# A change to a kernel

A Trainium2 kernel in raw Bass. Each change is traced through the code before it is run; then its result is given, and at the end why.

## The inputs

From the reference program:

~~~python
kernel_name = 'mk_sandwich_d2_jaxref_r8_ec12b3'
~~~

The reference program's inputs, by name, type and shape:

~~~text
L0_attn_x: float32 [4, 512, 256]
L0_attn_rms_w: float32 [256]
L0_attn_wq: float32 [256, 256]
L0_attn_bq: float32 [256]
L0_attn_wk: float32 [256, 256]
L0_attn_bk: float32 [256]
L0_attn_wv: float32 [256, 256]
L0_attn_bv: float32 [256]
L0_attn_wo: float32 [256, 256]
L0_attn_bo: float32 [256]
L0_ffn_Wg: float32 [256, 8]
L0_ffn_w1: float32 [8, 256, 1024]
L0_ffn_w2: float32 [8, 1024, 256]
L1_attn_W_qkv: float32 [768, 256]
L1_attn_W_proj: float32 [256, 256]
L1_ffn_gate_w: float32 [8, 256]
L1_ffn_w_gate: float32 [8, 128, 256]
L1_ffn_w_up: float32 [8, 128, 256]
L1_ffn_w_down: float32 [8, 256, 128]
L1_ffn_sh_gate: float32 [256, 256]
L1_ffn_sh_up: float32 [256, 256]
L1_ffn_sh_down: float32 [256, 256]
L1_ffn_se_gate_w: float32 [1, 256]
~~~

## The kernel

This version passes the check below. Parts that the changes do not touch are left out, as marked.

~~~python
from contextlib import ExitStack
import numpy as np
import concourse.bass as bass
from concourse import mybir
F32 = mybir.dt.float32
BF16 = mybir.dt.bfloat16
F32R = mybir.dt.float32r
I32 = mybir.dt.int32
U32 = mybir.dt.uint32
ALU = mybir.AluOpType
ACT = mybir.ActivationFunctionType
AX_X = mybir.AxisListType.X
P = 128
BATCH, SEQ, D = 4, 512, 256
HEADS, HD = 16, 16
# ... lines 16 to 20 left out
GROUPS = 4
HPG = HEADS // GROUPS
STEPS = BATCH * GROUPS
# ... lines 24 to 29 left out
CT = CAP // P
# ... lines 31 to 33 left out
def held(eng, gate, on, value):
    eng.wait_ge(on, value)
    eng.sem_inc(gate, 1)
class Joining:
    def __init__(self, nc, ctx, keep, tag, then_stats=True):
        self.nc, self.keep, self.then_stats = nc, keep, then_stats
        sb = lambda n, shape: ctx.enter_context(nc.sbuf_tensor(f"{tag}_{n}", shape, F32))
        sem = lambda n: ctx.enter_context(nc.semaphore(f"{tag}_{n}"))
# ... lines 42 to 48 left out
    def stats_of(self, src, n0, i):
        ins = self.nc.vector.bn_stats(self.stats[:, i, :],
                                      src[:, bass.ds(n0 + i, 1), :].rearrange("p a d -> p (a d)"))
# ... lines 52 to 109 left out
STACKS = 3
# ... lines 111 to 113 left out
def stack_buffers(sb, rope):
    q_tiles = HPG * (32 if rope else 64) // P
    return {"q_st": [sb(f"q_st{i}", [P, q_tiles, SEQ], F32R) for i in range(STACKS)],
            "k_st": [sb(f"k_st{i}", [P, HPG, SEQ], F32R) for i in range(STACKS)],
            "v": sb("v", [P, 2, TPB, HEADS, VW]), "nm": sb("nm", [P, q_tiles, TPB, P], F32R)}
def need(eng, sem, count):
    if count > 0:
        eng.wait_ge(sem, count)
def max_work(k):
# ... lines 123 to 128 left out
    return [(h, 0, h * P) for h in range(HPG)]
# ... lines 130 to 141 left out
def misc_plan(rope, q_tiles):
    start, done = {}, {}
    def put(name, T, s, done_T, done_s):
        start[name], done[name] = (T, s), (done_T, done_s)
# ... lines 146 to 155 left out
    for b in range(1, BATCH):
        T = (b - 1) * GROUPS
# ... lines 158 to 170 left out
    for b in range(BATCH - 1):
        T = (b + 1) * GROUPS
# ... lines 173 to 196 left out
    for name in sorted(start, key=lambda name: start[name]):
        T, at = start[name]
# ... lines 199 to 203 left out
        done_at.setdefault(done[name], []).append(name)
    return {name: (n % M_BANKS, n // M_BANKS) for n, name in enumerate(order)}, first, final, fills_at, done_at
def attention_phase(nc, keep, w, layer, route, w1=None, w2=None, early=None, stacks=None, wide=None):
    wide = wide or []
    rope = layer == 0
    scale = 2 * float(HD) ** -0.5 if rope else float(D) ** -0.5
    DIMS = HD // 2 if rope else HD
    SLOT = 32 if rope else 64
    Q_TILES = HPG * SLOT // P
    PER_TILE = HPG // Q_TILES
    ROWS = slice(2, 2 + 3 * DIMS)
    TILE_HEADS = P // DIMS
    PT = 2 * HEADS // TILE_HEADS
# ... lines 217 to 219 left out
    SHARED = TILE_HEADS // HPG
    FILL, FIRST, FINAL, FILLS_AT, DONE_AT = misc_plan(rope, Q_TILES)
    held_sems = []
    with ExitStack() as ctx:
        def sb(name, shape, dt=F32):
            return ctx.enter_context(nc.sbuf_tensor(f"a{layer}_{name}", shape, dt))
        def psum(name, shape, dt=F32):
            return ctx.enter_context(nc.psum_tensor(f"a{layer}_{name}", shape, dt))
        def sem(name):
            held_sems.append(nc.alloc_semaphore(name=f"a{layer}_{name}"))
            return held_sems[-1]
        if not rope:
            w_qk = sb("w_qk", [P, KC, 4, P])
            w_v, w_o = sb("w_v", [P, KC, D]), sb("w_o", [P, KC, D])
        identr = sb("identr", [P, P], F32R)
        if rope:
            w_qk, w_v, w_o, w_g, rms_w = early["qk"], early["v"], early["o"], early["g"], early["rms_w"]
            bias, bias_v, bias_o, rot = early["bias"], early["bias_v"], early["bias_o"], (early["rot1"], early["rot2"])
            part = [sb("part_q", [P, 2, SEQ]), sb("part_k", [P, 2, SEQ])]
            resid = sb("resid", [P, TPB, D])
        y_t = sb("y_t", [P, KC, SEQ])
        hi, lo = [[sb(f"{n}{i}", [P, SEQ], F32R) for i in range(2)] for n in ("hi", "lo")]
        stacks = stacks or stack_buffers(sb, rope)
        q_st, k_st, v, nm = stacks["q_st"], stacks["k_st"], stacks["v"], stacks["nm"]
        q_less = sb("q_less", [P, Q_TILES, SEQ], F32R)
        probs = sb("probs", [P, PROBS, SEQ])
        nmax = sb("nmax", [P, 2, TPB, HPG])
        pv_sb = sb("pv_sb", [P, SEQ])
        mask_f, masked_s = sb("mask_f", [P, SEQ]), [sb(f"masked_s{i}", [P, SEQ]) for i in range(2)]
        rsum = sb("rsum", [P, TPB, HPG])
        o_t = sb("o_t", [P, KC, SEQ])
        stats, moments = sb("stats", [P, TPB, 6]), sb("moments", [P, 2, TPB, 2])
        var_eps, inv = sb("var_eps", [P, 2, TPB]), sb("inv", [P, TPB])
        ps_a = [psum(f"ps_a{i}", [P, SEQ]) for i in range(A_BANKS)]
        ps_b = [psum(f"ps_b{i}", [P, SEQ]) for i in range(B_BANKS)]
        ps_pv = psum("ps_pv", [P, SEQ])
        ps_m = [psum(f"ps_m{i}", [P, SEQ]) for i in range(M_BANKS)]
        weights_in, cleared_rows, ones_in = sem("weights_in"), sem("cleared_rows"), sem("ones_in")
        mask_wide = sem("mask_wide")
        v_zeroed, v_ready, identr_ready = sem("v_zeroed"), sem("v_ready"), sem("identr_ready")
        y_first, y_ready = sem("y_first"), sem("y_ready")
        m_full, m_free = [[sem(f"{n}{i}") for i in range(M_BANKS)] for n in ("m_full", "m_free")]
# ... lines 262 to 267 stand in the diff
        centred, resid_ready = sem("centred"), sem("resid_ready")
        sub_stats, x_stats, sub_moments, x_moments = sem("sub_stats"), sem("x_stats"), sem("sub_moments"), sem("x_moments")
        sub_var, x_var, sub_root, x_root = sem("sub_var"), sem("x_var"), sem("sub_root"), sem("x_root")
        normed, joined = sem("normed"), sem("joined")
        wide_in, wide_hi, wide_lo = sem("wide_in"), sem("wide_hi"), sem("wide_lo")
        q_zeroed = sem("q_zeroed")
        gates, get_at = route["gates"], route["get_at"]
        if rope:
            n_stats, n_moments = sb("n_stats", [P, TILES, 6]), sb("n_moments", [P, TILES, 2])
            n_var, n_sq = sb("n_var", [P, TILES]), sb("n_sq", [P, TILES])
            ry_t = sb("ry_t", [P, KC, SEQ])
            logits, ex_in, expd = sb("logits", [P, TILES, E0]), sb("ex_in", [P, TILES, E0 + 2]), sb("expd", [P, TILES, E0 + 2])
            top, top_at, top_atf = sb("top", [P, TILES, 8]), sb("top_at", [P, TILES, 8], U32), sb("top_atf", [P, TILES, 2])
            total, inv_total = sb("total", [P, TILES]), sb("inv_total", [P, TILES])
            numbers = sb("numbers", [P, E0])
            hot, hot_sum = sb("hot", [P, 2, TILES, E0]), sb("hot_sum", [P, TILES, E0], BF16)
            prior = sb("prior", [P, TILES + 1, E0], BF16)
            before, ones = sb("before", [P, P], BF16), sb("ones", [P, P], BF16)
            picked, rank, fits = sb("picked", [P, 2, TILES, E0]), sb("rank", [P, 2, TILES]), sb("fits", [P, 2, TILES])
            slot, far, put_at = sb("slot", [P, 2, TILES]), sb("far", [P, 2, TILES]), sb("put_at", [P, 2, TILES], U32)
            n_chain, n_var_ready, n_root = sem("n_chain"), sem("n_var_ready"), sem("n_root")
            first_in, first_hi, first_lo, second_in = sem("first_in"), sem("first_hi"), sem("first_lo"), sem("second_in")
            route_consts, ry_ready, chain = sem("route_consts"), sem("ry_ready"), sem("chain")
            to_exp, exp_done, hot_ready = sem("to_exp"), sem("exp_done"), sem("hot_ready")
            slots_ready, scattered = sem("slots_ready"), sem("scattered")
        else:
            rows2 = [sb(f"rows2_{i}", [P, 2, D]) for i in range(DEEP)]
            c_stats, c_moments = sb("c_stats", [P, TPB, 6]), sb("c_moments", [P, 2, TPB, 2])
            c_var, c_inv = sb("c_var", [P, 2, TPB]), sb("c_inv", [P, TPB])
            gathered = [sem(f"gathered{i}") for i in range(DEEP)]
            scaled_done, summed, c_normed, c_joined = sem("scaled_done"), sem("summed"), sem("c_normed"), sem("c_joined")
            c_stats_done, c_moments_done, c_var_ready, c_root = [
                [sem(f"{n}{i}") for i in range(2)] for n in ("c_stats_done", "c_moments_done", "c_var_ready", "c_root")]
        SHARE = wide[0][1].shape[-1] // BATCH if wide else 1
        wide_raw = [sb(f"wide_raw{n}", [P, KC, SHARE]) for n in range(len(wide))]
        scratch = w["scratch"]
        def wide_cols(a, b):
            return a[:, :, b * SHARE:(b + 1) * SHARE]
        def bank(name):
            return ps_m[FILL[name][0]]
        def filled(eng, name):
            eng.wait_ge(m_full[FILL[name][0]], FILL[name][1] + 1)
        def emptied(eng, name):
# ... lines 311 to 316 stand in the diff
            return a.rearrange("p i h -> p (i h)")
        block = ctx.enter_context(nc.Block())
        @block.sync
        def _(sp):
            if not rope:
                for dst, src in ((w_qk[:, :, :, :], w["qk"]), (w_v[:, :, :], w["v"]), (w_o[:, :, :], w["o"])):
                    sp.dma_start(dst, src).then_inc(weights_in, 16)
            def store_pieces(b, at):
                j = ORDER[at]
                sp.wait_ge(pieces, b * PT + (at + 1))
                rows = slice(0, 2) if j < PT // 2 else slice(0, 3, 2)
                rest = 2 if j < PT // 2 else 1
                sp.dma_start(scratch[b % 2, j, rows].rearrange("r p s -> p r s"),
                             hi[at % 2][:, :].bitcast(F32).unsqueeze(1).to_broadcast([P, 2, SEQ]))\
                  .then_inc(pieces_out[at % 2], 16)
                sp.dma_start(scratch[b % 2, j, rest], lo[at % 2][:, :].bitcast(F32)).then_inc(pieces_out[at % 2], 16)
            def load_stacks(t):
                b, g = divmod(t, GROUPS)
                if g % SHARED == 0:
                    for i in range(2):
                        sp.wait_ge(pieces_out[i], 16 * b * PT + 32 * (g // SHARED + 1))
                if t >= STACKS:
                    sp.wait_ge(b_full, (t - STACKS + 1) * PROBS)
                elif not rope:
# ... lines 341 to 354 stand in the diff
                    slots = w["dispatched"][e * CAP:(e + 1) * CAP, :].rearrange("(p t) d -> p t d", t=CT)
                    a, n = at * CLEAR, min(CLEAR, CT - at * CLEAR)
                    sp.dma_start(slots[:, a:a + n, :], sub[:, TILES - CLEAR:TILES - CLEAR + n, :])\
# ... lines 358 to 364 stand in the diff
                load_stacks(t)
            for T in range(STEPS):
                b, g = divmod(T, GROUPS)
                if wide and g == 0:
                    if b > 0:
                        sp.wait_ge(wide_lo, b * len(wide))
                    for n, (src, _, _) in enumerate(wide):
                        sp.dma_start(wide_raw[n][:, :, :], wide_cols(src, b)).then_inc(wide_in, 16)
                if STACKS <= T + 1 < STEPS:
                    load_stacks(T + 1)
                if rope and T < 6:
                    clear_slots(3 * T, 3 * T + 3)
                if rope and T == 11:
                    sp.dma_start(w1["raw"][:, :, :], w["w1"][0].rearrange("(c p) f -> p c f", p=P)).then_inc(first_in, 16)
                if rope and T == 12:
                    sp.dma_start(w2["raw"][:, :, :], w["w2"][0].rearrange("(c p) d -> p c d", p=P)).then_inc(second_in, 16)
                if g in (1, 2) and b + 1 < BATCH:
                    for at in range(PT):
                        if (at == PT - 1) == (g == 2):
                            store_pieces(b + 1, at)
            if rope:
                sp.wait_ge(second_in, 16)
        @block.gpsimd
        def _(pool):
            def normalise(b, i):
                n = b * TPB + i
                if i == 0 and rope:
                    pool.wait_ge(n_chain, 5)
                elif i == 0:
                    pool.wait_ge(c_root[1], b + 1)
                if b == BATCH - 1 and i == 0 and rope:
                    pool.wait_ge(keep["cleared"], 16 * (E0 + 1) * -(-CT // CLEAR))
                nc.gpsimd.tensor_scalar(tile(sub, n), tile(x, n), mean[:, n:n + 1],
                                        (rin if rope else rstd)[:, n:n + 1], ALU.subtract, ALU.mult).then_inc(y_ready, 1)
            def causal(t, n):
                pool.wait_ge(exps, t * PROBS + (4, 8, 8, 10)[n])
                blocks = (probs[:, 0:4, 0:P], probs[:, 4:8, 0:P], probs[:, 4:8, 3 * P:SEQ],
                          probs[:, 8:10, :].rearrange("p k (h n) -> p (k h) n", h=2)[:, :, 0:P])[n]
                nc.gpsimd.affine_select(out=blocks, in_=blocks, compare_op=ALU.is_ge, fill=0.0, base=0,
                                        pattern=[[0, HPG], [1, P]], channel_multiplier=-1).then_inc(masked, 1)
# ... lines 405 to 437 left out
            def route_tables():
                nc.gpsimd.iota(numbers[:, :], [[1, E0]], base=0, channel_multiplier=0,
# ... lines 440 to 444 left out
                nc.gpsimd.affine_select(out=before[:, :], in_=before[:, :], compare_op=ALU.is_gt, fill=0.0, base=0,
# ... lines 446 to 488 left out
            for T in range(STEPS + 2):
                b, g = divmod(T, GROUPS)
                for s in range(MAXES):
# ... lines 492 to 502 left out
                    if rope and (T, s) in ((9, 1), (13, 0), (16, 8)):
                        root(1, (T - 8) // GROUPS)
# ... lines 505 to 518 left out
                        nc.gpsimd.tensor_tensor(w1["lo"][:, :, :], w1["raw"][:, :, :], w1["hi"][:, :, :].bitcast(F32),
                                                ALU.subtract).then_inc(first_lo, 1)
                    if rope and T == 14 and s in (3, 5, 7, 9):
                        scatter((s - 3) // 2)
                    if rope and T == 17 and s in (3, 5, 7, 9):
                        scatter(TPB + (s - 3) // 2)
                    if rope and b + 1 < BATCH:
                        if g == 1 and s == 6:
                            turn(b + 1, 0)
                        if g == 1 and s == 10:
                            lower(b + 1, 0)
                        if g == 2 and s == 3:
                            turn(b + 1, 1)
                        if g == 2 and s == 5:
                            lower(b + 1, 1)
                    if rope and 0 <= b - 1 and T < STEPS:
                        if g == 1 and s in (3, 4):
                            residual(b - 1, s - 3)
                        if g == 2 and s in (8, 9):
                            residual(b - 1, s - 6)
                    if wide and g == 2 and s in (4, 6) and b < BATCH:
                        n = s // 2 - 2
                        pool.wait_ge(wide_hi, b * len(wide) + n + 1)
                        nc.gpsimd.tensor_tensor(wide_cols(wide[n][2], b), wide_raw[n][:, :, :],
                                                wide_cols(wide[n][1], b).bitcast(F32), ALU.subtract).then_inc(wide_lo, 1)
            if rope:
                root(0, BATCH - 1)
                root(1, BATCH - 1)
                for n in range(2 * TPB, TILES):
                    scatter(n)
                pool.wait_ge(scattered, 16 * 2 * TILES)
        @block.scalar
        def _(act):
            def y_evac(b, c):
                name = ("yt", b, c)
                filled(act, name)
                if rope:
# ... lines 556 to 561 stand in the diff
                act.wait_ge(turned, b * 2 + which + 1)
                buffer_free(b, which)
                nc.scalar.copy(hi[which][:, :], part[which][:, 0, :]).then_inc(hi_done, 1)
            def upper_evac(b, j):
                name, at = ("pr", b, j), ORDER.index(j)
                filled(act, name)
                buffer_free(b, at)
                nc.scalar.copy(hi[at % 2][:, :], bank(name)[:, :]).then_inc(hi_done, 1)
            def v_evac(b, i):
                name = ("v", b, i)
                filled(act, name)
                if not rope and b < 2 and i == 0:
                    act.wait_ge(v_ready, 1)
                nc.scalar.copy(v[:, b % 2, 2 * i:2 * i + 2, :, 0:HD],
                               bank(name)[:, :].rearrange("p (i h d) -> p i h d", i=2, d=HD)).then_inc(free(name), 1)
            def less_evac(t, n):
                name = ("nm", t, n)
                filled(act, name)
                nc.scalar.copy(q_less[:, n, :], bank(name)[:, :]).then_inc(free(name), 1)
            def o_evac(b, c):
                name = ("ot", b, c)
                filled(act, name)
                if rope:
                    nc.scalar.activation(o_t[:, c, :], bank(name)[:, :], ACT.Identity,
                                         bias=bias_v[:, c:c + 1]).then_inc(free(name), 1)
                else:
                    nc.scalar.copy(o_t[:, c, :], bank(name)[:, :]).then_inc(free(name), 1)
            def out_evac(b, half):
                name = ("out", b, half)
                filled(act, name)
                n = b * TPB + 2 * half
                nc.scalar.copy(sub[:, n:n + 2, :], bank(name)[:, :].rearrange("p (i d) -> p i d", i=2))\
                    .then_inc(free(name), 1)
            def route_evac(b, c):
                name = ("rt", b, c)
                filled(act, name)
                if b > 0:
# ... lines 599 to 618 left out
            def level(which, like):
                shape = list(like.shape)
                source = keep["level"][:, which:which + 1]
                for _ in shape[2:]:
                    source = source.unsqueeze(1)
                return source.to_broadcast(shape)
            def clear_stack(i):
                nc.scalar.copy(k_st[i][:, :, :], level(0, k_st[i][:, :, :])).then_inc(cleared_rows, 1)
                nc.scalar.copy(q_st[i][:, :, :], level(0, q_st[i][:, :, :])).then_inc(q_zeroed, 1)
                act.wait_ge(cleared_rows, i + 1)
                for h in range(HPG):
                    base = h % PER_TILE * SLOT
                    rows = k_st[i][base:base + SLOT, h, :]
                    nc.scalar.copy(rows, keep["level"][base:base + SLOT, 1:2].to_broadcast([SLOT, SEQ])).then_inc(ones_in, 1)
            if not rope:
                clear_stack(0)
                nc.scalar.copy(nm[:, :, :, :], level(0, nm[:, :, :, :])).then_inc(v_zeroed, 1)
                for b in range(2):
                    for i in range(TPB):
                        nc.scalar.copy(v[:, b, i, :, HD:VW], level(0, v[:, b, i, :, HD:VW])).then_inc(v_zeroed, 1)
                act.wait_ge(v_zeroed, 2 * TPB + 1)
                for b in range(2):
                    last = nc.scalar.copy(v[:, b, :, :, HD:HD + 1].rearrange("p i h c -> p i (h c)"),
                                          level(1, v[:, b, :, :, HD:HD + 1].rearrange("p i h c -> p i (h c)")))
                last.then_inc(v_ready, 1)
                for i in range(1, STACKS):
                    clear_stack(i)
            if rope:
                act.wait_ge(keep["early_in"]["rms_w"], 16)
            for c in range(KC):
                y_evac(0, c)
            if rope:
                upper(0, 0)
                upper(0, 1)
            else:
                for j in ORDER[0:2]:
# ... lines 655 to 660 stand in the diff
            else:
                act.wait_ge(keep["early_in"]["bias_v"], 16)
            for T in range(STEPS + 2):
                b, g = divmod(T, GROUPS)
                for s in range(MAXES):
                    for name in DONE_AT.get((T, s), ()):
                        if name[0] == "nm":
                            less_evac(T - 1, name[2])
                    if prob_at(T, s):
                        t, k = prob_at(T, s)
                        act.wait_ge(b_full, t * PROBS + k + 1)
                        if k in (0, 4, 8):
                            need(act, pv_done, (t - 1) * 3 + (k // 4 + 1))
                        nc.scalar.activation(probs[:, k, :], ps_b[k % B_BANKS][:, :], ACT.Exp,
                                             scale=scale).then_inc(exps, 1)
                    for name in DONE_AT.get((T, s), ()):
                        if name[0] not in ("nm", "otr"):
                            evac(name)
                    if s == 6 and 0 <= T - 2 < STEPS:
                        act.wait_ge(pv_done, (T - 2) * 3 + 3)
                        if T - 3 >= 0:
                            filled(act, ("otr", T - 3, 0))
                        nc.scalar.copy(pv_sb[:, :], ps_pv[:, :]).then_inc(pv_copied, 1)
                    if rope and (T, s) in ((13, 6), (16, 9)):
                        route_exp((T - 13) // 3)
                    if rope and T == 13 and s == 6:
                        act.wait_ge(first_in, 16)
                        nc.scalar.copy(w1["hi"][:, :, :], w1["raw"][:, :, :]).then_inc(first_hi, 1)
                    if rope and b + 1 < BATCH:
                        if g == 1 and s == 8:
                            upper(b + 1, 0)
                        if g == 2 and s == 4:
                            upper(b + 1, 1)
                    if wide and g == 1 and s in (3, 6) and b < BATCH:
                        n = s // 3 - 1
                        act.wait_ge(wide_in, 32 * (b + 1))
# ... lines 697 to 708 left out
        def _(pe):
# ... lines 710 to 712 left out
            def max_unit(t, k):
# ... lines 714 to 716 left out
                for h, i, at in max_work(k):
                    wd = (i + 1) * P
                    last = nc.tensor.matmul(ps[:, at:at + wd], q_st[t % STACKS][:, h // PER_TILE, i * P:wd],
                                            k_st[t % STACKS][:, h, 0:wd], start=True, stop=(k < 10),
# ... lines 721 to 724 left out
            def prob_unit(t, k):
# ... lines 726 to 730 left out
                for h, j, at in prob_work(k):
                    wd = SEQ - j * P
                    last = nc.tensor.matmul(ps[:, at:at + wd], k_st[t % STACKS][:, h, j * P:(j + 1) * P],
                                            q_less[:, h // PER_TILE, j * P:SEQ], start=True, stop=True,
                                            skip_group_check=True)
                last.then_inc(b_full, 1)
            def less(t, n):
# ... lines 738 to 745 left out
                nc.tensor.matmul(ps[:, :], identr[:, :], q_st[t % STACKS][:, n, :], start=False, stop=True,
                                 skip_group_check=True).then_inc(m_full[FILL[name][0]], 1)
            def pv(t, j):
                b, g = divmod(t, GROUPS)
                for h in range(HPG):
# ... lines 751 to 753 left out
                    last = nc.tensor.matmul(ps_pv[h * VW:(h + 1) * VW, at:SEQ], v[:, b % 2, j, g * HPG + h, :], rhs,
# ... lines 755 to 763 left out
            def fill(name, half):
# ... lines 765 to 789 left out
                elif kind in ("yt", "ot", "rt"):
# ... lines 791 to 794 left out
                    else:
                        emptied(pe, ("otr", b * GROUPS + 2, 0))
                        emptied(pe, ("otr", b * GROUPS + 3, 0))
# ... lines 798 to 808 left out
                        last.then_inc(full, 1)
                else:
                    if kind == "out" and half == 0:
                        emptied(pe, ("ot", b, 0))
                        emptied(pe, ("ot", b, 1))
                    i = 2 * n + half
                    for c in range(KC):
                        last = nc.tensor.matmul(ps[:, half * D:(half + 1) * D],
                                                (y_t if kind == "v" else o_t)[:, c, i * P:(i + 1) * P],
                                                (w_v if kind == "v" else w_o)[:, c, :], start=(c == 0),
                                                stop=(c == KC - 1))
                    if half == 1:
                        last.then_inc(full, 1)
            if not rope:
                pe.wait_ge(weights_in, 16 * 3)
            def fill_whole(name):
                fill(name, 0)
                if name[0] in HALVED:
                    fill(name, 1)
            for i in range(TPB):
                pe.wait_ge(y_first, i + 1)
                for c in range(KC):
                    last = nc.tensor.transpose(bank(("yt", 0, c))[:, i * P:(i + 1) * P], sub[:, i, c * P:(c + 1) * P],
                                               ident[:, :])
                    if i == TPB - 1:
                        last.then_inc(m_full[FILL["yt", 0, c][0]], 1)
            for name in FIRST[KC:]:
                if rope and name in (("pr", 0, 0), ("v", 0, 0)):
                    pe.wait_ge(keep["early_in"]["qk" if name[0] == "pr" else "v"], 16)
                fill_whole(name)
            if rope:
                for n in ("o", "g"):
                    pe.wait_ge(keep["early_in"][n], 16)
            pe.wait_ge(identr_ready, 1)
            for T in range(STEPS + 2):
                for s in range(MAXES):
                    if T < STEPS:
# ... lines 846 to 852 stand in the diff
                    for name, half in FILLS_AT.get((T, s), ()):
                        fill(name, half)
                    if s == 2 and 0 <= T - 2 < STEPS:
                        if (T - 2) % GROUPS == 0:
                            emptied(pe, ("v", (T - 2) // GROUPS, 0))
                            emptied(pe, ("v", (T - 2) // GROUPS, 1))
                        pe.wait_ge(masked, (T - 2) * 4 + 3)
                        need(pe, pv_copied, T - 2)
                        pv(T - 2, 0).then_inc(pv_done, 1)
                        pv(T - 2, 1)
                        pv(T - 2, 3).then_inc(pv_done, 1)
                    if s == 5 and 0 <= T - 2 < STEPS:
                        pe.wait_ge(masked, (T - 2) * 4 + 4)
                        pv(T - 2, 2).then_inc(pv_done, 1)
            for name in FINAL:
                fill_whole(name)
        @block.vector
        def _(dve):
            def first_rows():
                for i in range(TPB):
                    nc.vector.tensor_scalar(tile(sub, i), tile(x, i), mean[:, i:i + 1], (rin if rope else rstd)[:, i:i + 1],
                                            ALU.subtract, ALU.mult).then_inc(y_first, 1)
            def small_constants():
                nc.vector.tensor_copy(identr[:, :], ident[:, :]).then_inc(identr_ready, 1)
                nc.vector.memset(mask_f[:, 0:SEQ - P], 0.0).then_inc(mask_wide, 1)
                nc.vector.tensor_copy(mask_f[:, SEQ - P:SEQ], mask_q[:, :]).then_inc(mask_wide, 1)
                dve.wait_ge(mask_wide, 2)
            def rotate(b, j):
                name = ("pr", b, j)
                filled(dve, name)
                if j % 2 == 0:
                    need(dve, pieces, (b - 1) * 2 + j // 2 + 1)
                nc.vector.scalar_tensor_tensor(part[j // 2][:, j % 2, :], bank(name)[:, :], bias[:, j:j + 1],
                                               rot[j % 2][:, :], ALU.add, ALU.mult).then_inc(free(name), 1)
                dve.wait_ge(free(name), FILL[name][1] + 1)
                dve.sem_inc(rotated, 1)
            def turn_first():
# ... lines 890 to 897 left out
            def lower_evac(b, j):
                name, at = ("pr", b, j), ORDER.index(j)
                dve.wait_ge(hi_done, b * PT + at + 1)
# ... lines 901 to 904 left out
            def project_evac(b, j):
                if rope:
                    rotate(b, j)
                else:
                    lower_evac(b, j)
            def unit_max(t, k):
# ... lines 911 to 929 left out
                nc.vector.tensor_reduce(nmax[:, t % 2, 0, :], ps[:, :].rearrange("p (h n) -> p h n", h=HPG), AX_X, ALU.max,
                                        negate=True).then_inc(a_free, 1)
            def split_max(t):
# ... lines 933 to 935 left out
                cols = nm[:, :, :, :].rearrange("p q i (h c) -> p q i h c", c=SLOT)
# ... lines 937 to 944 left out
            def o_norm(t):
                b, g = divmod(t, GROUPS)
                name = ("otr", t, 0)
                filled(dve, name)
                ps = bank(name)[:, :].rearrange("p (i h c) -> p i h c", h=HPG, c=VW)
                nc.vector.reciprocal(rsum[:, :, :], ps[:, :, :, HD]).then_inc(rsum_ready, 1)
                dve.wait_ge(rsum_ready, t + 1)
                nc.vector.tensor_tensor(
                    sub[:, b * TPB:(b + 1) * TPB, g * HPG * HD:(g + 1) * HPG * HD].rearrange("p i (h d) -> p i h d", d=HD),
                    ps[:, :, :, 0:HD],
                    rsum[:, :, :].unsqueeze(3).to_broadcast([P, TPB, HPG, HD]), ALU.mult).then_inc(free(name), 1)
# ... lines 956 to 1003 left out
            def choose_top(b):
                name = ("lg", b, 0)
                at = slice(b * TPB, (b + 1) * TPB)
# ... lines 1007 to 1013 left out
            def choose_at(b):
                at = slice(b * TPB, (b + 1) * TPB)
# ... lines 1016 to 1024 left out
            def count(b):
                at = slice(b * TPB, (b + 1) * TPB)
# ... lines 1027 to 1036 left out
            def place(b):
                name = ("rk", b, 0)
                at = slice(b * TPB, (b + 1) * TPB)
# ... lines 1040 to 1054 left out
            def weigh(b):
                at = slice(b * TPB, (b + 1) * TPB)
# ... lines 1057 to 1064 left out
            def first_variance():
# ... lines 1066 to 1075 left out
                at = slice(TPB, TILES)
                nc.vector.tensor_scalar(n_var[:, at], n_moments[:, at, 1], EPS, None, ALU.add).then_inc(n_var_ready, 1)
                nc.vector.tensor_copy(mean[:, at], n_moments[:, at, 0])
            def first_square():
                at = slice(TPB, TILES)
                dve.wait_ge(n_root, 1)
                nc.vector.tensor_tensor(n_sq[:, at], n_moments[:, at, 1], rstd[:, at], ALU.mult).then_inc(n_chain, 1)
                dve.wait_ge(n_chain, 3)
                nc.vector.tensor_tensor(n_sq[:, at], n_sq[:, at], rstd[:, at], ALU.mult).then_inc(n_chain, 1)
                dve.wait_ge(n_chain, 4)
                nc.vector.tensor_scalar(n_var[:, at], n_sq[:, at], EPS, None, ALU.add).then_inc(n_var_ready, 1)
            def first_scale():
                at = slice(TPB, TILES)
# ... lines 1089 to 1104 left out
                last.then_inc(c_moments_done[which], 1)
                dve.wait_ge(c_moments_done[which], b + 1)
                if which == 1:
                    nc.vector.tensor_copy(mean[:, b * TPB:(b + 1) * TPB], c_moments[:, 1, :, 0])
                nc.vector.tensor_scalar(c_var[:, which, :], c_moments[:, which, :, 1], EPS, None,
                                        ALU.add).then_inc(c_var_ready[which], 1)
            def combine_normalise(b, i):
                n = b * TPB + i
                if i == 0:
                    dve.wait_ge(c_root[0], b + 1)
                nc.vector.tensor_scalar(tile(sub, n), tile(sub, n), c_moments[:, 0, i, 0:1], c_inv[:, i:i + 1],
                                        ALU.subtract, ALU.mult).then_inc(c_normed, 1)
            def combine_add(b):
                n0 = b * TPB
                dve.wait_ge(c_normed, n0 + TPB)
                nc.vector.tensor_tensor(x[:, n0:n0 + TPB, :], x[:, n0:n0 + TPB, :], sub[:, n0:n0 + TPB, :],
                                        ALU.add).then_inc(c_joined, 1)
            def combine_stats(b, i):
                if i == 0:
                    dve.wait_ge(c_joined, b + 1)
                nc.vector.bn_stats(c_stats[:, i, :], tile(x, b * TPB + i)).then_inc(c_stats_done[1], 1)
            def evac(name):
                kind, b, n = name
                if kind == "pr":
                    project_evac(b, n)
                elif kind == "out" and rope:
                    out_evac(b, n)
                elif kind == "otr":
                    o_norm(b)
                elif kind == "lg":
                    choose_top(b)
                elif kind == "rk":
                    place(b)
            if rope:
                first_rows()
                small_constants()
# ... lines 1141 to 1152 stand in the diff
                small_constants()
                for i in range(TPB):
                    combine_sum(0, i)
                combine_variance(0, 0)
                for i in range(TPB):
                    combine_normalise(0, i)
                combine_add(0)
                for i in range(TPB):
                    combine_stats(0, i)
                combine_variance(1, 0)
                dve.wait_ge(c_root[1], 1)
                first_rows()
                for i in range(2):
                    combine_sum(1, i)
                for j in ORDER[0:2]:
                    project_evac(0, j)
                for i in range(2, TPB):
                    combine_sum(1, i)
                combine_variance(0, 1)
                for i in range(TPB):
                    combine_normalise(1, i)
                combine_add(1)
                for i in range(TPB):
                    combine_stats(1, i)
                combine_variance(1, 1)
                for j in ORDER[2:4]:
                    project_evac(0, j)
                dve.wait_ge(v_ready, 1)
            for T in range(STEPS + 2):
                b, g = divmod(T, GROUPS)
                for s in range(MAXES):
                    if T < STEPS:
                        unit_max(T, s)
                    for name in DONE_AT.get((T, s), ()):
                        evac(name)
                    if g == 3 and s in (6, 7, 8, 9) and 0 <= b - 1 and T < STEPS:
# ... lines 1189 to 1274 left out
def setup_phase(nc, keep, x_in, early, stacks, w):
    x, ident, identb = keep["x"], keep["ident"], keep["identb"]
    with ExitStack() as ctx:
        filled, built = ctx.enter_context(nc.semaphore("filled")), ctx.enter_context(nc.semaphore("built"))
        rows_zeroed = [ctx.enter_context(nc.semaphore(f"rows_zeroed{i}")) for i in range(STACKS)]
        ones_put, pads_zeroed = ctx.enter_context(nc.semaphore("ones_put")), ctx.enter_context(nc.semaphore("pads_zeroed"))
        q_st, k_st, v, nm = stacks["q_st"], stacks["k_st"], stacks["v"], stacks["nm"]
# ... lines 1282 to 1295 left out
        def _(act):
# ... lines 1297 to 1299 left out
            for i in (0, 2):
                act.wait_ge(rows_zeroed[i], 1)
                for h in range(HPG):
                    rows = slice(h * 32, h * 32 + 32)
                    nc.scalar.copy(k_st[i][rows, h, :], keep["level"][rows, 1:2].to_broadcast([32, SEQ])).then_inc(ones_put, 1)
        @block.vector
        def _(dve):
            nc.vector.memset(k_st[0][:, :, :].bitcast(F32), 0.0).then_inc(rows_zeroed[0], 1)
            nc.vector.memset(nm[:, :, :, :].bitcast(F32), 0.0).then_inc(pads_zeroed, 1)
            for i in range(STACKS):
                nc.vector.memset(q_st[i][:, :, :].bitcast(F32), 0.0).then_inc(pads_zeroed, 1)
            nc.vector.memset(v[:, :, :, :, HD:VW], 0.0).then_inc(pads_zeroed, 1)
            dve.wait_ge(pads_zeroed, 2 + STACKS)
            nc.vector.memset(v[:, :, :, :, HD:HD + 1], 1.0).then_inc(pads_zeroed, 1)
            dve.wait_ge(rows_zeroed[1], 1)
            for h in range(HPG):
                nc.vector.memset(k_st[1][h * 32:h * 32 + 32, h, :].bitcast(F32), 1.0).then_inc(ones_put, 1)
        @block.gpsimd
        def _(pool):
# ... lines 1319 to 1321 left out
            for i in (1, 2):
                nc.gpsimd.memset(k_st[i][:, :, :].bitcast(F32), 0.0).then_inc(rows_zeroed[i], 1)
# ... lines 1324 to 1327 left out
            for m in (ident, identb):
                nc.gpsimd.affine_select(out=m[:, :], in_=m[:, :], compare_op=ALU.not_equal, fill=1.0, base=0,
                                        pattern=[[-1, P]], channel_multiplier=1).then_inc(built, 1)
            nc.gpsimd.affine_select(out=keep["mask_q"][:, :], in_=keep["mask_q"][:, :], compare_op=ALU.is_ge, fill=NEG,
                                    base=0, pattern=[[-1, P]], channel_multiplier=1).then_inc(built, 1)
def norm_phase(nc, keep):
    x, mean, rstd, rin = keep["x"], keep["mean"], keep["rstd"], keep["rin"]
    lo, hi = 0, TPB
    with ExitStack() as ctx:
        def sb(n, shape, dt=F32):
            return ctx.enter_context(nc.sbuf_tensor(f"norm_{n}", shape, dt))
        def sem(n):
            return ctx.enter_context(nc.semaphore(f"norm_{n}"))
# ... lines 1341 to 1353 left out
        def _(dve):
            done = [0]
            def after(ins):
                done[0] += 1
                ins.then_inc(chain, 1)
                dve.wait_ge(chain, done[0])
# ... lines 1360 to 1394 left out
def expert_phase(nc, keep, w, w1, w2):
    ident = keep["ident"]
    PAIR = 2
# ... lines 1398 to 1401 left out
    with ExitStack() as ctx:
        def sb(n, shape, dt=F32):
            return ctx.enter_context(nc.sbuf_tensor(f"exp_{n}", shape, dt))
        def sem(n):
            return ctx.enter_context(nc.semaphore(f"exp_{n}"))
        def banks(n, count):
            return [ctx.enter_context(nc.psum_tensor(f"exp_ps_{n}{i}", [P, SEQ], F32)) for i in range(count)]
        rows = [sb(f"rows{i}", [P, CT, D]) for i in range(PAIR)]
# ... lines 1410 to 1424 left out
        def t_block(n):
            width = min(SEQ, KC * CAP - n * SEQ)
            return slice(0, width), slice(n * SEQ, n * SEQ + width)
        def load_rows(sp, e, p):
            sp.dma_start(rows[p][:, :, :], dispatched[bass.ds(e * CAP, CAP), :].rearrange(
# ... lines 1430 to 1439 left out
        def _(sp):
# ... lines 1441 to 1464 left out
            for n in range(O_FILLS):
                cols = slice(n * SEQ, min((n + 1) * SEQ, CT * D))
# ... lines 1467 to 1483 left out
        def _(act):
            def t_upper(it, p, n):
                src, dst = t_block(n)
                act.wait_ge(t_full, fills(it, p, T_FILLS, n + 1))
                nc.scalar.copy(x_t[0][:, dst], ps_t[(p * T_FILLS + n) % T_BANKS][:, src]).then_inc(t_hi, 1)
# ... lines 1489 to 1493 left out
            with act.Fori(0, E0 // PAIR) as it:
                for p in range(PAIR):
                    for n in range(U_FILLS):
                        f, half = divmod(n, 2)
# ... lines 1498 to 1507 left out
        def _(dve):
# ... lines 1509 to 1511 left out
            def t_lower(it, p, n):
                src, dst = t_block(n)
                dve.wait_ge(t_hi, fills(it, p, T_FILLS, n + 1))
                nc.vector.tensor_tensor(x_t[1][:, dst], ps_t[(p * T_FILLS + n) % T_BANKS][:, src],
                                        x_t[0][:, dst].bitcast(F32), ALU.subtract).then_inc(t_free, 1)
# ... lines 1517 to 1525 left out
            with dve.Fori(0, E0 // PAIR) as it:
                for p in range(PAIR):
                    for n in range(U_FILLS):
                        f, half = divmod(n, 2)
                        cols = slice(half * HALF, (half + 1) * HALF)
# ... lines 1531 to 1541 left out
        def _(pe):
            def transposes(it, p, fill):
                pe.wait_ge(t_free, fills(it, p, T_FILLS, fill + 1))
                bank = ps_t[(p * T_FILLS + fill) % T_BANKS]
                for n in range(4 * fill, min(4 * fill + 4, KC * CT)):
                    c, t = divmod(n, CT)
                    last = nc.tensor.transpose(bank[:, n % 4 * P:(n % 4 + 1) * P],
                                               rows[p % PAIR][:, t, c * P:(c + 1) * P], ident[:, :])
# ... lines 1550 to 1592 left out
def dense_phase(nc, keep, w, wide, out):
# ... lines 1594 to 1600 left out
    with ExitStack() as ctx:
# ... lines 1602 to 1605 left out
        def sem(n):
            return ctx.enter_context(nc.semaphore(f"dense_{n}"))
# ... lines 1608 to 1647 left out
        def _(pool):
            nc.gpsimd.iota(numbers[:, :], [[1, E1]], base=0, channel_multiplier=0,
# ... lines 1650 to 1654 left out
            for m in range(BLOCKS + 1):
                b, n = divmod(m, HB)
# ... lines 1657 to 1677 left out
        def _(act):
# ... lines 1679 to 1696 left out
            for m in range(BLOCKS + 1):
                b, n = divmod(m, HB)
# ... lines 1699 to 1726 left out
        def _(pe):
# ... lines 1728 to 1757 left out
            def hidden(m):
                b, n = divmod(m, HB)
# ... lines 1760 to 1773 left out
            def spread(m):
                b, n = divmod(m, HB)
# ... lines 1776 to 1783 left out
            def down(m):
                b, n = divmod(m, HB)
# ... lines 1786 to 1798 left out
            for m in range(BLOCKS + DOWN_LAG):
                b, n = divmod(m, HB)
# ... lines 1801 to 1816 left out
        def _(dve):
# ... lines 1818 to 1869 left out
            for m in range(BLOCKS + 1):
                b, n = divmod(m, HB)
# ... lines 1872 to 1920 left out
def program(nc, io, out):
    with ExitStack() as ctx:
        keep = keep_all(nc, ctx)
        scratch = [nc.dram_tensor(f"scratch{i}", (2, n, 3, P, SEQ), F32, kind="Internal").ap() for i, n in enumerate((2, 4))]
# ... lines 1925 to 1932 left out
        with ExitStack() as moe:
# ... lines 1934 to 1938 left out
            first = {n[3:]: a for n, a in io.items() if n.startswith("a0_")} | experts | {"scratch": scratch[0]}
            with ExitStack() as soon:
                early = {n: soon.enter_context(nc.sbuf_tensor(f"early_{n}", shape, F32))
                         for n, shape in (EARLY | SECOND).items()}
                stacks = stack_buffers(lambda n, shape, dt=F32: soon.enter_context(nc.sbuf_tensor(f"a0_{n}", shape, dt)), True)
# ... lines 1944 to 1950 left out
        attention_phase(nc, keep, {n[3:]: a for n, a in io.items() if n.startswith("a1_")}
                        | {"scratch": scratch[1], "results": results}, 1, route, wide=wide)
# ... lines 1953 to 1987 left out
~~~

## The check

Each version is built for the chip and then run in the instruction-level simulator with its race detector on. The run must end, and the outputs must be finite and agree with the reference within bounds. A version can fail by a data race, a semaphore race, a deadlock, NaN or inf, wrong values, a read of memory that it has not written, or a refusal by the build. The simulator fills memory that was never written with NaN and refuses most reads of bytes that still belong to an earlier tile.

## Change 1, to the kernel above

~~~diff
--- before.py
+++ after.py
@@ -262,6 +262,7 @@
         rotated, turned, hi_done, pieces = sem("rotated"), sem("turned"), sem("hi_done"), sem("pieces")
         pieces_out = [sem(f"pieces_out{i}") for i in range(2)]
         stacked = [sem(f"stacked{i}") for i in range(STACKS)]
+        first_q, first_k = sem("first_q"), [sem(f"first_k{h}") for h in range(HPG)]
         a_full, a_free, b_full, exps = sem("a_full"), sem("a_free"), sem("b_full"), sem("exps")
         nm_hi, nm_ready = sem("nm_hi"), sem("nm_ready")
         masked, pv_done, pv_copied, rsum_ready = sem("masked"), sem("pv_done"), sem("pv_copied"), sem("rsum_ready")
@@ -311,6 +312,14 @@
             eng.wait_ge(m_free[FILL[name][0]], FILL[name][1] + 1)
         def free(name):
             return m_free[FILL[name][0]]
+        def load_head(eng, t, h, of_k, done):
+            b, g = divmod(t, GROUPS)
+            tile_no, at = divmod(g * HPG + h, TILE_HEADS)
+            base = h % PER_TILE * SLOT
+            rows = slice(base + ROWS.start, base + ROWS.stop)
+            dst = k_st[t % STACKS][rows, h, :] if of_k else q_st[t % STACKS][rows, h // PER_TILE, :]
+            src = scratch[b % 2, of_k * PT // 2 + tile_no].rearrange("r (d h) s -> r d h s", h=TILE_HEADS)
+            eng.dma_start(dst.bitcast(F32), src[:, :, at, :].rearrange("r d s -> (r d) s")).then_inc(done, 16)
         def tile(a, n):
             return a[:, n, :]
         def flat(a):
@@ -341,14 +350,8 @@
                     sp.wait_ge(q_zeroed, t + 1)
                     sp.wait_ge(ones_in, (t + 1) * HPG)
                 for h in range(HPG):
-                    tile_no, at = divmod(g * HPG + h, TILE_HEADS)
-                    base = h % PER_TILE * SLOT
-                    rows = slice(base + ROWS.start, base + ROWS.stop)
-                    for j, dst in ((tile_no, q_st[t % STACKS][rows, h // PER_TILE, :]),
-                                   (PT // 2 + tile_no, k_st[t % STACKS][rows, h, :])):
-                        src = scratch[b % 2, j].rearrange("r (d h) s -> r d h s", h=TILE_HEADS)
-                        sp.dma_start(dst.bitcast(F32), src[:, :, at, :].rearrange("r d s -> (r d) s"))\
-                          .then_inc(stacked[t % STACKS], 16)
+                    for of_k in range(2):
+                        load_head(sp, t, h, of_k, stacked[t % STACKS])
             def clear_slots(first, last):
                 for m in range(first, last):
                     e, at = divmod(m, 2)
@@ -358,7 +361,12 @@
                       .then_inc(keep["cleared"], 16)
             for at in range(2):
                 store_pieces(0, at)
-            load_stacks(0)
+            for i in range(2):
+                sp.wait_ge(pieces_out[i], 32)
+            if not rope:
+                sp.wait_ge(q_zeroed, 1)
+            for h in range(HPG):
+                load_head(sp, 0, h, 0, first_q)
             for at in range(2, PT):
                 store_pieces(0, at)
             for t in range(1, STACKS):
@@ -556,6 +564,13 @@
                     nc.scalar.mul(y_t[:, c, :], bank(name)[:, :], rms_w[:, c:c + 1]).then_inc(free(name), 1)
                 else:
                     nc.scalar.copy(y_t[:, c, :], bank(name)[:, :]).then_inc(free(name), 1)
+            def first_keys():
+                for i in range(2):
+                    act.wait_ge(pieces_out[i], 32)
+                if not rope:
+                    act.wait_ge(ones_in, HPG)
+                for h in range(HPG):
+                    load_head(act, 0, h, 1, first_k[h])
             def buffer_free(b, j):
                 need(act, pieces_out[j % 2], 32 * (b * PT // 2 + j // 2))
             def upper(b, which):
@@ -655,6 +670,7 @@
                     upper_evac(0, j)
             for i in range(2):
                 v_evac(0, i)
+            first_keys()
             if not rope:
                 for j in ORDER[2:4]:
                     upper_evac(0, j)
@@ -846,7 +862,12 @@
                         if s == 0:
                             if not rope and T < STACKS:
                                 pe.wait_ge(ones_in, (T + 1) * HPG)
-                            pe.wait_ge(stacked[T % STACKS], 16 * 2 * HPG * (T // STACKS + 1))
+                            if T > 0:
+                                pe.wait_ge(stacked[T % STACKS], 16 * 2 * HPG * (T // STACKS + min(T % STACKS, 1)))
+                        if (T, s) == (0, 0):
+                            pe.wait_ge(first_q, 16 * HPG)
+                        if T == 0 and s < HPG:
+                            pe.wait_ge(first_k[s], 16)
                         max_unit(T, s)
                     if prob_at(T, s):
                         prob_unit(*prob_at(T, s))
@@ -1141,12 +1162,10 @@
                 first_variance()
                 for n in ("bias", "rot1", "rot2"):
                     dve.wait_ge(keep["early_in"][n], 16)
-                for j in range(2):
-                    project_evac(0, j)
-                first_square()
-                for j in range(2, 4):
+                for j in range(4):
                     project_evac(0, j)
                 turn_first()
+                first_square()
                 lower_first()
                 first_scale()
             else:
~~~

### Trace

1. Hunks in order.
 - Adds semaphores `first_q` and `first_k[0..3]`.
 - Adds `load_head`, a DMA from `scratch` into `q_st` or `k_st`.
 - `load_stacks` now calls it with `stacked[t % STACKS]`.
 - SP replaces `load_stacks(0)` by waits on `pieces_out`, `q_zeroed` and four q loads on `first_q`.
 - Adds `first_keys` on ACT: waits, then four k loads on `first_k[h]`.
 - Calls it after the two `v_evac`.
 - PE: new counts on `stacked`, plus waits on `first_q` and `first_k[s]`.
 - DVE, layer 0: `first_square()` moves behind `project_evac(0, 2)`, `project_evac(0, 3)` and `turn_first()`.

2. Addresses. Does `of_k * PT // 2 + tile_no` name the old tile? Layer 0: DIMS 8, TILE_HEADS 16, PT 2, so q reads tile 0 and k tile 1. Layer 1: DIMS 16, TILE_HEADS 8, PT 4, so q reads tile 0 and k tile 2 for heads 0..3. The product is formed before the division, giving PT // 2 for k. Rows are base+2 to base+26 (layer 0) or base+50 (layer 1), as before. Destination partitions come from dim 0, and both sides are F32 through the bitcast, so there is no cast. The Trainium skill's DMA page lets ACT issue plain copies through the hardware generator. Operands are legal.

3. Counts on `stacked`. Slot 0 no longer receives t=0. Each later load adds 8 DMAs x 16 = 128. T=1: 128*(0+1)=128, T=2: 128. T=3: 128*(1+0)=128, the first load to slot 0. T=4: 256, the second to slot 1. T=6: 256, from t=3 and 6. T=14: 128*(4+1)=640, five loads (2,5,8,11,14). T=15: 640, five loads (3,6,9,12,15). Every wait equals its full total. Could a later load's increments satisfy a wait early? Load t+3 is issued only after `b_full` reaches (t+1)*PROBS, which PE gives after waiting for load t. Exact.

4. T=0 on PE. At s=0 it waits `first_q` >= 64, four DMAs of 16, nothing else on that semaphore, and `first_k[0]` >= 16. At s=1,2,3 it waits for heads 1,2,3. Does unit s read a head above s? The first lines of `max_work` are left out. The printed last case packs four 128-column blocks, and `stop=(k < 10)` points to eleven units. Widths per head are 512, 384, 256, 128; a 512-column bank holds one head of 512 or one of 384, so eight units hold one head each, two hold pairs and one holds all. With either order of heads (k%4 or k//2), units 0..3 need no head above s. By s=4 all four have been awaited. The `less` and `prob_unit` reads of t=0 follow in PE order. What is printed raises no early read.

5. Are scratch tiles written before the ACT reads? `store_pieces(0, 0)` and `(0, 1)` each issue two DMAs of 16 on `pieces_out[0]` and `pieces_out[1]`. A wait for 32 on both demands all four in full, matching the skill's DMA rule that only the full increment means landed data. Can a third store add to the count first? In layer 1 `store_pieces(0, 2)` waits `pieces` >= 3, which needs `lower_evac` after `hi_done` 3, which comes from ACT's third `upper_evac`, behind `first_keys` in ACT order. In layer 0 the next store is for b=1 and needs `upper(1, 0)`, also behind it. SP passes its own waits before it issues another store. The two waits are unambiguous.

6. Destination initialisation. Layer 1: `clear_stack(0)` writes all of k, then waits `cleared_rows` and writes ones, four increments of `ones_in`. `first_keys` waits `ones_in` >= HPG = 4, so both writes of k_st[0] are complete. SP waits `q_zeroed` >= 1, the completed zero copy of q_st[0]. q does not receive the ones, so dropping `ones_in` from the q side loses nothing. `load_stacks(1)` still has both waits. Layer 0: `setup_phase` fills the buffers in an earlier block, and the old SP loads had no extra wait either; whether the block's end orders ACT's queue too rests on a block joining all engines. PE keeps its own `ones_in` wait.

7. Reuse of stack 0 and scratch[0]. `load_stacks(3)` waits `b_full` >= PROBS; PE raised it after the waits on `first_q` and every `first_k`, so the ACT-queue writes have landed and been read. For b=2, stores to scratch[0] occur at T=5 and 6 after `load_stacks(6)` waited `b_full` >= 4*PROBS, so the ACT DMA reads are finished. SP order is no longer shared with these reads, but this chain supplies it.

8. Does ACT now block something that feeds `pieces_out`? Layer 1: ACT has given `hi_done` 1 and 2 before `first_keys`. DVE runs batch 0's combine, `first_rows`, `combine_sum(1, 0..1)`, then `project_evac` for ORDER[0:2], giving `pieces` 1 and 2; the printed ACT prologue feeds the combine nothing. The next ACT call, `upper_evac` at position 2, already needed `pieces_out[0]` >= 32, so the wait mostly moves forward. Layer 0: ACT has done both `upper` calls, and of ACT's work `lower_first` needs only those. PE's prologue needs ACT's yt and v evacuations, both before `first_keys`. No cycle is visible.

9. Moved `first_square`. It waits `n_root` >= 1 and `n_chain` 3 and 4. Its increments keep their order among themselves. Could `turn_first` or the projections need its result? They touch `part`, `bias`, `rot` and banks; `first_square` touches `n_sq`, `n_var`, `n_moments`, `rstd`. The root producer is in left-out lines; the visible `root` calls are on Pool, and no printed ACT prologue line provides it. Pool's `normalise` needs `n_chain` 5, given after this. Its result arrives later, but `first_scale` still follows it. `lower_first` still follows `first_square`, as before, so ACT's new wait depends on `n_root` without closing a loop through ACT.

10. Resources. Five more semaphores per attention phase are small against the 256 on the core, of which some are reserved; the printed names come to well under a hundred per phase. No SBUF or PSUM is added.

11. Weighing. No certain fault appears. The riskiest new access is ACT's DMA read of scratch k pieces into k_st[0]; `act.wait_ge(pieces_out[i], 32)` closes its source, `act.wait_ge(ones_in, HPG)` its destination, and `first_k[s]` its readers. What remains is the hidden head order and any hidden user of `stacked`. The forecast is a pass.

Verdict before the run: it passes the check (chance of passing: 88 in 100).

### Result

The version passed the check. It also gave the right result on a Trainium2 chip.

## Why change 1 passed

A near version failed with a data race:

~~~text
RaceCondition: Single-core race (core 0)
READ(a0_q_st0) without proper synchronization with prior op WRITE(a0_q_st0) that updates a0_first_stack1 to 16, but this READ only waited on a0_first_stack1 >= 0. The prior op is SDMA packets on HWDGE queue of SP (qSPDynamicHW) engines 0,1,2,3,4,5,6,7,8,9,10,11 (#19 on engine 0).
Prior Instruction I-189 :  SP DMACopy out=[dt.float32@a0_q_st0_set+17408:[[512, 24], [1, 512]]] in=[dt.float32@scratch0_set+512:[[8192, 24], [1, 512]]] queue=qSPDynamicHW mode=Copy oob_is_err=True cce_op=AluOpType.bypass single_packet=False ant_dge_precooked=True  update:S[a0_first_stack1]+=16
[cut]
~~~

From that version to this one:

~~~diff
--- before.py
+++ after.py
@@ -262,5 +262,6 @@
         rotated, turned, hi_done, pieces = sem("rotated"), sem("turned"), sem("hi_done"), sem("pieces")
         pieces_out = [sem(f"pieces_out{i}") for i in range(2)]
-        stacked, first_stack = [sem(f"stacked{i}") for i in range(STACKS)], [sem(f"first_stack{h}") for h in range(HPG)]
+        stacked = [sem(f"stacked{i}") for i in range(STACKS)]
+        first_q, first_k = sem("first_q"), [sem(f"first_k{h}") for h in range(HPG)]
         a_full, a_free, b_full, exps = sem("a_full"), sem("a_free"), sem("b_full"), sem("exps")
         nm_hi, nm_ready = sem("nm_hi"), sem("nm_ready")
@@ -366,5 +367,5 @@
                 sp.wait_ge(q_zeroed, 1)
             for h in range(HPG):
-                load_head(sp, 0, h, 0, first_stack[h])
+                load_head(sp, 0, h, 0, first_q)
             for at in range(2, PT):
                 store_pieces(0, at)
@@ -570,5 +571,5 @@
                     act.wait_ge(ones_in, HPG)
                 for h in range(HPG):
-                    load_head(act, 0, h, 1, first_stack[h])
+                    load_head(act, 0, h, 1, first_k[h])
             def buffer_free(b, j):
                 need(act, pieces_out[j % 2], 32 * (b * PT // 2 + j // 2))
@@ -864,6 +865,8 @@
                             if T > 0:
                                 pe.wait_ge(stacked[T % STACKS], 16 * 2 * HPG * (T // STACKS + min(T % STACKS, 1)))
+                        if (T, s) == (0, 0):
+                            pe.wait_ge(first_q, 16 * HPG)
                         if T == 0 and s < HPG:
-                            pe.wait_ge(first_stack[s], 32)
+                            pe.wait_ge(first_k[s], 16)
                         max_unit(T, s)
                     if prob_at(T, s):
~~~

The easiest place to break is the q side. `max_unit` reads `q_st[t % STACKS][:, h // PER_TILE, i * P:wd]`, which spans all 128 partitions. In layer 0 `PER_TILE` is 4, so head 0's matmul also reads, as its stationary operand, the rows of heads 1 to 3. Keys differ: `k_st[t % STACKS][:, h, 0:wd]` gives each head its own columns, so a wait per head is enough there.

The line that keeps q right is `pe.wait_ge(first_q, 16 * HPG)` at (0, 0): four DMAs of 16 make 64, so all have landed.

The near version loaded q with `load_head(sp, 0, h, 0, first_stack[h])`, and PE waited only `first_stack[s]` for 32. The message names the write at `a0_q_st0_set+17408`. 17408 / 512 = 34 = 32 + 2, the first row of head 1, with 24 rows. The read had waited on `a0_first_stack1 >= 0`, that is, not at all. The reader's id is cut; it is likely a matmul of `max_unit(0, 0)`.

The deciding rule comes from the code and the message: a read needs the completion of every DMA that writes bytes it reads, also those of other heads. The DMA page of the Trainium skill adds that only the full increment means landed data.

The trace in hindsight. Step 4 decided it by counting `first_q` to 64, and recounted this holds, as do 128, 256 and 640 in step 3. It did not say why all four q loads are needed before head 0: the shared q tile read over every partition. Step 11 named the scratch read and the k destination as riskiest, while the near run shows the q read was the exposed one. Step 4's head order per unit is inferred, since most of `max_work` is left out. Step 5 relies on `ORDER`, steps 8 and 9 on unprinted helper bodies and the root producer, step 6 on what a block's end joins. The simulator pass settles for its run that no unit met a missing head and no cycle arose; the chip result was right too.

To carry over. When one wait for a whole stack is split into waits per head, check for each operand whether a head's matmul reads only that head's bytes. An operand packed by partitions and read over all of them needs the load of every head packed in it complete before the first matmul that reads it.
